# Layer-1 gate and left projections moved from split high/low matmuls to plain fp32 matmuls, with the split buffers, semaphores and helper steps removed

A Trainium2 kernel in raw Bass, reviewed for correctness before it was run.

## The reference

~~~python
import numpy as np
import jax
import jax.numpy as jnp
def _softmax(x, axis=-1):
    return jax.nn.softmax(x, axis=axis)
def _gelu(x):
    return jax.nn.gelu(x, approximate=True)
def _silu(x):
    return jax.nn.silu(x)
def _sigmoid(x):
    return jax.nn.sigmoid(x)
def _layernorm(x, axis=-1, eps=1e-05):
    m = jnp.mean(x, axis=axis, keepdims=True)
    v = jnp.var(x, axis=axis, keepdims=True)
    return (x - m) / jnp.sqrt(v + eps)
def _scatter_add(tgt, idx, src, axis=0):
    return tgt.at[idx].add(src)
def _segment_sum(src, seg, n):
    return jax.ops.segment_sum(src, seg, n)
kernel_name = 'mk_conv_seq_d2_conv_nhwc128_r4_410a8e'
def setup_inputs(seed: int=0):
    np.random.seed(seed)
    _w = jnp.asarray
    def _rec_inputs():
        import jax
        import jax.numpy as jnp
        _gk = jax.random.key(seed)
        x = -0.000125 + 0.9999 * jax.random.normal(jax.random.fold_in(_gk, 1), (1, 128, 128, 32), jnp.float32)
        return x
    x = _rec_inputs()
    def _L0_conv_setup():
        import jax, jax.numpy as jnp
        import numpy as np
        EPS = 1e-05
        def _layernorm(x, w, b):
            m = jnp.mean(x, axis=-1, keepdims=True)
            v = jnp.mean(jnp.square(x - m), axis=-1, keepdims=True)
            return (x - m) * jax.lax.rsqrt(v + EPS) * w + b
        key = jax.random.key(seed)
        ks = jax.random.split(key, 8)
        N, S, Z, E = (1, 128, 32, 32)
        scale = 0.02
        return {'pair_repr': jax.random.normal(ks[0], (N, S, S, Z), dtype=jnp.float32), 'ln1_w': jnp.ones((Z,), jnp.float32), 'ln1_b': jnp.zeros((Z,), jnp.float32), 'left1': jax.random.normal(ks[1], (Z, E), jnp.float32) * scale, 'left2': jax.random.normal(ks[2], (Z, E), jnp.float32) * scale, 'right1': jax.random.normal(ks[3], (Z, E), jnp.float32) * scale, 'right2': jax.random.normal(ks[4], (Z, E), jnp.float32) * scale, 'ln2_w': jnp.ones((E,), jnp.float32), 'ln2_b': jnp.zeros((E,), jnp.float32), 'out_w': jax.random.normal(ks[5], (E, Z), jnp.float32) * scale, 'gate': jax.random.normal(ks[6], (Z, Z), jnp.float32) * scale}
    _L0_conv_all = _L0_conv_setup()
    _L0_conv_in = {k: v for k, v in _L0_conv_all.items() if k in ('ln1_w', 'ln1_b', 'left1', 'left2', 'right1', 'right2', 'ln2_w', 'ln2_b', 'out_w', 'gate')}
    del _L0_conv_all
    def _L1_conv_setup():
        import jax, jax.numpy as jnp
        import numpy as np
        LN_EPS = 1e-05
        def _layer_norm(x, scale, bias):
            mu = jnp.mean(x, axis=-1, keepdims=True)
            var = jnp.mean(jnp.square(x - mu), axis=-1, keepdims=True)
            return (x - mu) * jax.lax.rsqrt(var + LN_EPS) * scale + bias
        key = jax.random.key(seed)
        ks = jax.random.split(key, 8)
        B, N, C, H = (1, 96, 32, 32)
        s_in = 1.0 / np.sqrt(C)
        s_h = 1.0 / np.sqrt(H)
        return {'pair': jax.random.normal(ks[0], (B, N, N, C), jnp.float32), 'W_left': jax.random.normal(ks[1], (C, H), jnp.float32) * s_in, 'b_left': jnp.zeros((H,), jnp.float32), 'W_right': jax.random.normal(ks[2], (C, H), jnp.float32) * s_in, 'b_right': jnp.zeros((H,), jnp.float32), 'W_gate': jax.random.normal(ks[3], (C, H), jnp.float32) * s_in, 'b_gate': jnp.zeros((H,), jnp.float32), 'W_eq': jax.random.normal(ks[4], (C, H), jnp.float32) * s_in, 'b_eq': jnp.zeros((H,), jnp.float32), 'W_out': jax.random.normal(ks[5], (H, C), jnp.float32) * s_h, 'b_out': jnp.zeros((C,), jnp.float32), 'ln_scale': jnp.ones((C,), jnp.float32), 'ln_bias': jnp.zeros((C,), jnp.float32)}
    _L1_conv_all = _L1_conv_setup()
    _L1_conv_in = {k: v for k, v in _L1_conv_all.items() if k in ('W_left', 'b_left', 'W_right', 'b_right', 'W_gate', 'b_gate', 'W_eq', 'b_eq', 'W_out', 'b_out', 'ln_scale', 'ln_bias')}
    del _L1_conv_all
    return {'x': x, 'L0_conv_ln1_w': _L0_conv_in['ln1_w'], 'L0_conv_ln1_b': _L0_conv_in['ln1_b'], 'L0_conv_left1': _L0_conv_in['left1'], 'L0_conv_left2': _L0_conv_in['left2'], 'L0_conv_right1': _L0_conv_in['right1'], 'L0_conv_right2': _L0_conv_in['right2'], 'L0_conv_ln2_w': _L0_conv_in['ln2_w'], 'L0_conv_ln2_b': _L0_conv_in['ln2_b'], 'L0_conv_out_w': _L0_conv_in['out_w'], 'L0_conv_gate': _L0_conv_in['gate'], 'L1_conv_W_left': _L1_conv_in['W_left'], 'L1_conv_b_left': _L1_conv_in['b_left'], 'L1_conv_W_right': _L1_conv_in['W_right'], 'L1_conv_b_right': _L1_conv_in['b_right'], 'L1_conv_W_gate': _L1_conv_in['W_gate'], 'L1_conv_b_gate': _L1_conv_in['b_gate'], 'L1_conv_W_eq': _L1_conv_in['W_eq'], 'L1_conv_b_eq': _L1_conv_in['b_eq'], 'L1_conv_W_out': _L1_conv_in['W_out'], 'L1_conv_b_out': _L1_conv_in['b_out'], 'L1_conv_ln_scale': _L1_conv_in['ln_scale'], 'L1_conv_ln_bias': _L1_conv_in['ln_bias']}
def reference(x, L0_conv_ln1_w, L0_conv_ln1_b, L0_conv_left1, L0_conv_left2, L0_conv_right1, L0_conv_right2, L0_conv_ln2_w, L0_conv_ln2_b, L0_conv_out_w, L0_conv_gate, L1_conv_W_left, L1_conv_b_left, L1_conv_W_right, L1_conv_b_right, L1_conv_W_gate, L1_conv_b_gate, L1_conv_W_eq, L1_conv_b_eq, L1_conv_W_out, L1_conv_b_out, L1_conv_ln_scale, L1_conv_ln_bias):
    import jax
    import jax.numpy as jnp
    def _L0_conv_ref(pair_repr, ln1_w, ln1_b, left1, left2, right1, right2, ln2_w, ln2_b, out_w, gate):
        import jax, jax.numpy as jnp
        import numpy as np
        EPS = 1e-05
        def _layernorm(x, w, b):
            m = jnp.mean(x, axis=-1, keepdims=True)
            v = jnp.mean(jnp.square(x - m), axis=-1, keepdims=True)
            return (x - m) * jax.lax.rsqrt(v + EPS) * w + b
        residual = pair_repr
        x = _layernorm(pair_repr, ln1_w, ln1_b)
        left = jax.nn.sigmoid(x @ left1) * (x @ left2)
        right = jax.nn.sigmoid(x @ right1) * (x @ right2)
        p = jnp.einsum('nsre,nkre->nske', left, right)
        p = _layernorm(p, ln2_w, ln2_b)
        g = jax.nn.sigmoid(jnp.einsum('nsrz,zy->nsry', x, gate))
        q = jnp.einsum('nrse,ez->nsrz', p, out_w) * g
        return residual + q
    def _L1_conv_ref(pair, W_left, b_left, W_right, b_right, W_gate, b_gate, W_eq, b_eq, W_out, b_out, ln_scale, ln_bias):
        import jax, jax.numpy as jnp
        import numpy as np
        LN_EPS = 1e-05
        def _layer_norm(x, scale, bias):
            mu = jnp.mean(x, axis=-1, keepdims=True)
            var = jnp.mean(jnp.square(x - mu), axis=-1, keepdims=True)
            return (x - mu) * jax.lax.rsqrt(var + LN_EPS) * scale + bias
        left = pair @ W_left + b_left
        right = pair @ W_right + b_right
        gate = jax.nn.sigmoid(pair @ W_gate + b_gate)
        left = left + (pair @ W_eq + b_eq)
        right_sum = jnp.sum(right, axis=2, keepdims=True)
        out = left * right_sum
        out = out * gate
        out = out @ W_out + b_out
        return _layer_norm(out + pair, ln_scale, ln_bias)
    def _gn(v, G=32, eps=1e-05):
        B_, H_, W_, C_ = v.shape
        g = v.reshape(B_, H_, W_, G, C_ // G)
        m = jnp.mean(g, axis=(1, 2, 4), keepdims=True)
        s = jnp.var(g, axis=(1, 2, 4), keepdims=True)
        return ((g - m) / jnp.sqrt(s + eps)).reshape(v.shape)
    def _ln_c(v, eps=1e-06):
        m = jnp.mean(v, axis=-1, keepdims=True)
        s = jnp.var(v, axis=-1, keepdims=True)
        return (v - m) / jnp.sqrt(s + eps)
    def _ln_t(v, eps=1e-05):
        m = jnp.mean(v, axis=-1, keepdims=True)
        s = jnp.var(v, axis=-1, keepdims=True)
        return (v - m) / jnp.sqrt(s + eps)
    def _to_tokens(v):
        B_, H_, W_, C_ = v.shape
        return v.reshape(B_, H_ * W_, C_)
    def _from_tokens(t, like):
        return t.reshape(like.shape)
    x = _L0_conv_ref(x, L0_conv_ln1_w, L0_conv_ln1_b, L0_conv_left1, L0_conv_left2, L0_conv_right1, L0_conv_right2, L0_conv_ln2_w, L0_conv_ln2_b, L0_conv_out_w, L0_conv_gate)
    x = _L1_conv_ref(x, L1_conv_W_left, L1_conv_b_left, L1_conv_W_right, L1_conv_b_right, L1_conv_W_gate, L1_conv_b_gate, L1_conv_W_eq, L1_conv_b_eq, L1_conv_W_out, L1_conv_b_out, L1_conv_ln_scale, L1_conv_ln_bias)
    return x
_drawn_inputs = setup_inputs
def setup_inputs(seed=0):
    import zlib
    import numpy as np
    out = dict(_drawn_inputs(seed))
    spreads = {'L0_conv_ln1_w': (1.0, 0.57),
     'L0_conv_ln1_b': (0.0, 0.1),
     'L0_conv_ln2_w': (1.0, 0.6),
     'L0_conv_ln2_b': (0.0, 0.1),
     'L1_conv_b_left': (0.0, 0.1),
     'L1_conv_b_right': (0.0, 0.1),
     'L1_conv_b_gate': (0.0, 0.27),
     'L1_conv_b_eq': (0.0, 0.1),
     'L1_conv_b_out': (0.0, 0.8),
     'L1_conv_ln_scale': (1.0, 0.2),
     'L1_conv_ln_bias': (0.0, 0.1)}
    factors = {'L0_conv_left1': 5.885, 'L0_conv_right1': 8.0, 'L0_conv_gate': 8.0}
    for name, (base, spread) in spreads.items():
        noise = np.random.default_rng([zlib.crc32(name.encode()), seed]).standard_normal(out[name].shape)
        drawn = base * np.exp(spread * noise) if base else spread * noise
        out[name] = jnp.asarray(drawn.astype(out[name].dtype))
    for name, factor in factors.items():
        out[name] = (out[name] * factor).astype(out[name].dtype)
    return out
~~~

## The kernel before

This version passed the check below.

Parts that the change does not touch are left out, as marked.

~~~python
import concourse.bass as bass
from concourse import mybir
from contextlib import ExitStack
P = 128
CH = 32
GRP = P // CH
CHUNKS = 8
SPC = P // CHUNKS
COLS = SPC * CH
BLK = COLS // P
EPS = 1e-5
MATS = ["left1", "right1", "left2", "right2", "gate0", "out0", "wleft", "weq", "wgate", "wright", "wout"]
VECS = ["ln1_w", "ln1_b", "ln2_w", "ln2_b", "b_left", "b_eq", "b_right", "b_gate", "b_out"]
ROWS = ["ln_scale", "ln_bias"]
SUMS1 = [(0, 8), (8, 16), (16, 32), (32, 48), (48, 64), (64, 96), (96, 112), (112, 128)]
ROOTS1 = [(0, 8), (8, 16), (16, 32), (32, 48), (48, 64), (64, 96), (96, 128)]
TURNS = [(0, 8), (8, 16)] + [(16 * n, 16 * n + 16) for n in range(1, 8)]
OWN_CENTRE = 1
WARM_UP = 10
SPLIT_FROM = 2
LOW_POOL = [2, 3]
LOW_DVE = [c for c in range(SPLIT_FROM, CHUNKS) if c not in LOW_POOL]
POOL_SQ = 5
FIRST2 = 3 * SPC
GATE0_BANK = [0, 1, 3, 4, 5, 6, 7, 3]
GATES_FIRST = 2
ROOTS3 = [(0, 2), (2, 4), (4, 6), (6, 7), (7, 8)]
ROOT3_AT = {5: 0, 7: 1, 9: 2}
SCALE_AT = {6: [0], 7: [1], 8: [2], 9: [3]}
BIAS_AT = {7: [0], 8: [1], 9: [2, 3]}
def holding(ranges, s):
    return next(n for n, (lo, hi) in enumerate(ranges) if lo <= s < hi)
def pair_layers(nc, x, weights, rows, out):
    fp32, fp32r = mybir.dt.float32, mybir.dt.float32r
    ALU, ACT, AX = mybir.AluOpType, mybir.ActivationFunctionType, mybir.AxisListType
# ... lines 36 to 38 left out
    with ExitStack() as ctx:
        def sb(name, shape, dt=fp32):
            return ctx.enter_context(nc.sbuf_tensor(name, shape, dt))
        def sem(name):
            return ctx.enter_context(nc.semaphore(name))
# ... lines 44 to 48 left out
        lr_blk = sb("lr_blk", [P, GRP, 4, CH])
        lr_high = sb("lr_high", [P, GRP, 4, CH], fp32r)
        lr_low = sb("lr_low", [P, GRP, 4, CH], fp32r)
        gate0_blk = sb("gate0_blk", [P, P])
        out0_raw_blk = sb("out0_raw_blk", [P, P])
        out0_scaled = sb("out0_scaled", [P, CH])
        out0_blk = sb("out0_blk", [P, P])
        q_bias = sb("q_bias", [P, 1])
        leq = sb("leq", [P, CH])
        leq_blk = sb("leq_blk", [P, P])
        centre_scaled = sb("centre_scaled", [P, P])
        wout_scaled = sb("wout_scaled", [P, P])
        leq_bias = sb("leq_bias", [P, 1])
        gate1_bias = sb("gate1_bias", [P, 1])
        gate1_blk = sb("gate1_blk", [P, P])
        proj_high = sb("proj_high", [P, 2, P], fp32r)
        proj_low = sb("proj_low", [P, 2, P], fp32r)
        right_blk = sb("right_blk", [P, P])
        right_bias = sb("right_bias", [P, 1])
        wout_mean = sb("wout_mean", [P, 1])
        wout_c = sb("wout_c", [P, CH])
        wout_blk = sb("wout_blk", [P, P])
        x_tok = sb("x_tok", [P, P, CH])
        xc = sb("xc", [P, P, CH])
        sq = sb("sq", [P, P, CH])
        xnT = sb("xnT", [P, CHUNKS, COLS])
        xn_high = sb("xn_high", [P, 3, COLS], fp32r)
        xn_low = sb("xn_low", [P, 3, COLS], fp32r)
        sig_lr = sb("sig_lr", [P, 3, COLS])
        lr = sb("lr", [P, 2 * CH, P])
        p_sb = sb("p_sb", [P, CH, P])
        acc_p = sb("acc_p", [P, 4, P])
        acc_q = sb("acc_q", [P, 2, 4, P])
        gT = sb("gT", [P, CHUNKS, COLS])
        st = sb("st", [P, 3, P])
        sums1 = sb("sums1", [P, 4, P])
        std = sb("std", [P, 3, P])
        rstd = sb("rstd", [P, 3, P])
        eps = sb("eps", [P, 1])
        scratch = sb("scratch", [P, 1])
        t_tok = sb("t_tok", [P, 2, SPC, CH])
        tT = sb("tT", [P, 2, COLS])
        u = sb("u", [P, 2, COLS])
        x1T = sb("x1T", [P, 3, COLS])
        x1_high, x1_low = xn_high, xn_low
        x1_sum = sb("x1_sum", [P, CHUNKS, BLK])
        rsum = sb("rsum", [P, CHUNKS, BLK])
        sig1 = sb("sig1", [P, 2, COLS])
        o_a = sb("o_a", [P, 2, COLS])
        oT = sb("oT", [P, 2, COLS])
        p_sq = sq[:].rearrange("p s c -> p (s c)").rearrange("p (e s) -> p e s", s=P)
        y = lr[:, 0:CH, :].rearrange("p f s -> p (f s)").rearrange("p (s c) -> p s c", c=CH)
        yn = lr[:, CH:2 * CH, :].rearrange("p f s -> p (f s)").rearrange("p (s c) -> p s c", c=CH)
        bank = ctx.enter_context(nc.psum_tensor("bank", [P, 8, COLS], fp32))
        def vec(name):
            i = len(MATS) * CH + VECS.index(name)
            return w_rep[:, i:i + 1]
        def mat(name):
            i = MATS.index(name) * CH
            return w_rep[:, i:i + CH]
        x_in = [sem(f"x_in{b}") for b in range(len(SUMS1))]
        w_in, r_in, x_out = sem("w_in"), sem("r_in"), sem("x_out")
        zeroed, consts, blocks, centre_ready = sem("zeroed"), sem("consts"), sem("blocks"), sem("centre_ready")
        out0_scaled_ready, wprod, out0_ready = sem("out0_scaled_ready"), sem("wprod"), sem("out0_ready")
        wout_centred = sem("wout_centred")
        sum1, minus1, sumsq1, diff1 = sem("sum1"), sem("minus1"), sem("sumsq1"), sem("diff1")
        mean1, centred1_pool, squared1 = sem("mean1"), sem("centred1_pool"), sem("squared1")
        var1, root1, rstd1 = sem("var1"), sem("root1"), sem("rstd1")
        xn_ready, xn_pool = sem("xn_ready"), sem("xn_pool")
        lr_blk_ready, centre0 = sem("lr_blk_ready"), sem("centre0")
        step, eps_set, warm = sem("step"), sem("eps_set"), sem("warm")
        proj_split, x1_high_ready, x1_low_ready = sem("proj_split"), sem("x1_high_ready"), sem("x1_low_ready")
        lr_high_ready = sem("lr_high_ready")
        lr_split, xn_high_ready = sem("lr_split"), sem("xn_high_ready")
        xn_low_pool, xn_low_dve = sem("xn_low_pool"), sem("xn_low_dve")
        bo_ps, biases = sem("bo_ps"), sem("biases")
        xnT_ps, xnT_ready = sem("xnT_ps"), sem("xnT_ready")
        lr_ps, lr_sig, lr_ready = sem("lr_ps"), sem("lr_sig"), sem("lr_ready")
        tri_ps, p_ready, psq_ready = sem("tri_ps"), sem("p_ready"), sem("psq_ready")
        squares_pool, var2, root2, rstd2 = sem("squares_pool"), sem("var2"), sem("root2"), sem("rstd2")
        pool_step = sem("pool_step")
        g_ps, g_ready = sem("g_ps"), sem("g_ready")
        t0_ready, t_ready, tT_ps, tT_ready = sem("t0_ready"), sem("t_ready"), sem("tT_ps"), sem("tT_ready")
        q_ps, xT_ps, x1_ready = sem("q_ps"), sem("xT_ps"), sem("x1_ready")
        rs_ps, rs_ready, l_ps, g1_ps, sig1_ready = (
            sem("rs_ps"), sem("rs_ready"), sem("l_ps"), sem("g1_ps"), sem("sig1_ready"))
        oa_ready, oT_ready = sem("oa_ready"), sem("oT_ready")
        y_ps, y_ready, ysq_ready = sem("y_ps"), sem("y_ready"), sem("ysq_ready")
# ... lines 137 to 140 left out
        TT, Q, XT, L, G, RS, Y = 0, 1, 2, 3, 4, 5, 6
        SCALED = Q
        def low_bits(engine, c, done):
            return engine.tensor_tensor(xn_low[:, c % 3], xnT[:, c], xn_high[:, c % 3],
                                        ALU.subtract).then_inc(done, 1)
        block = ctx.enter_context(nc.Block())
        @block.sync
        def _(sp):
            for b, (lo, hi) in enumerate(SUMS1):
                sp.dma_start(x_tok[:, lo:hi, :], x_tok_dram[:, lo:hi, :]).then_inc(x_in[b], 16)
            for c in range(CHUNKS - 1):
# ... lines 152 to 157 left out
            sp.wait_ge(x_out, 16 * CHUNKS)
        @block.gpsimd
        def _(pool):
            nc.gpsimd.memset(mask[:], 0.0).then_inc(zeroed, 1)
            nc.gpsimd.memset(ident[:], 0.0).then_inc(zeroed, 1)
            pool.wait_ge(zeroed, 2)
            nc.gpsimd.affine_select(out=ident[:], in_=ident[:], compare_op=ALU.not_equal, fill=1.0,
                                    base=0, pattern=[[-1, P]], channel_multiplier=1).then_inc(consts, 1)
            for g in range(GRP):
                pool.wait_ge(consts, 1 + g)
                nc.gpsimd.memset(mask[g * CH:(g + 1) * CH, g, :], 1.0).then_inc(consts, 1)
            def centre(b):
                lo, hi = SUMS1[b]
                pool.wait_ge(mean1, b + 1)
                nc.gpsimd.tensor_tensor(xc[:, lo:hi, :], x_tok[:, lo:hi, :],
                                        sums1[:, 0:1, lo:hi].rearrange("p a s -> p s a")
                                        .to_broadcast([P, hi - lo, CH]),
                                        ALU.subtract).then_inc(centred1_pool, 1)
            def normalise1(n):
                lo, hi = TURNS[n]
                pool.wait_ge(rstd1, holding(ROOTS1, lo) + 1)
                pool.wait_ge(centred1_pool, holding(SUMS1, lo) + 1 - OWN_CENTRE)
                nc.gpsimd.tensor_tensor(xc[:, lo:hi, :], xc[:, lo:hi, :],
                                        rstd[:, 0:1, lo:hi].rearrange("p a s -> p s a").to_broadcast([P, hi - lo, CH]),
                                        ALU.mult).then_inc(xn_pool, 1)
            def block_diagonal(dst, src):
                nc.gpsimd.tensor_tensor(dst.rearrange("p (g c) -> p g c", g=GRP),
                                        src.rearrange("p (a c) -> p a c", a=1).to_broadcast([P, GRP, CH]),
                                        mask[:], ALU.mult).then_inc(blocks, 1)
            def low(c):
                pool.wait_ge(xn_high_ready, c - SPLIT_FROM + 1)
                low_bits(nc.gpsimd, c, xn_low_pool)
            pool.wait_ge(consts, 5)
            pool.wait_ge(w_in, 16)
            nc.gpsimd.tensor_scalar(out0_scaled[:], mat("out0"), vec("ln2_w"), None, ALU.mult
                                    ).then_inc(out0_scaled_ready, 1)
            block_diagonal(out0_raw_blk[:], mat("out0"))
            nc.gpsimd.tensor_tensor(lr_blk[:],
                                    w_rep[:, 0:4 * CH].rearrange("p (a m c) -> p a m c", a=1, m=4)
                                    .to_broadcast([P, GRP, 4, CH]),
# ... lines 198 to 211 left out
            block_diagonal(gate0_blk[:], mat("gate0"))
            nc.gpsimd.tensor_tensor(leq[:], mat("wleft"), mat("weq"), ALU.add).then_inc(pool_step, 1)
            nc.gpsimd.tensor_tensor(leq_bias[:], vec("b_left"), vec("b_eq"), ALU.add).then_inc(pool_step, 1)
            pool.wait_ge(pool_step, 2)
            block_diagonal(leq_blk[:], leq[:])
            block_diagonal(gate1_blk[:], mat("wgate"))
            block_diagonal(right_blk[:], mat("wright"))
            pool.wait_ge(wout_centred, 1)
            block_diagonal(wout_blk[:], wout_c[:])
            pool.wait_ge(r_in, 16)
            pool.wait_ge(blocks, 6)
            for dst, blk in ((centre_scaled, centre_blk), (wout_scaled, wout_blk)):
                nc.gpsimd.tensor_tensor(dst[:].rearrange("p (g c) -> p g c", g=GRP),
                                        blk[:].rearrange("p (g c) -> p g c", g=GRP),
                                        row_rep[:, 0:1, :].to_broadcast([P, GRP, CH]),
                                        ALU.mult).then_inc(out_scaled, 1)
            for n, blk in enumerate((leq_blk, gate1_blk)):
                nc.gpsimd.tensor_copy(proj_high[:, n], blk[:]).then_inc(proj_split, 1)
            pool.wait_ge(proj_split, 2)
            for n, blk in enumerate((leq_blk, gate1_blk)):
                nc.gpsimd.tensor_tensor(proj_low[:, n], blk[:], proj_high[:, n],
                                        ALU.subtract).then_inc(proj_split, 1)
            for b in range(1, POOL_SQ):
                pool.wait_ge(psq_ready, b + 1)
                if b > 1:
                    pool.wait_ge(pool_step, 2 + b - 1)
                prev = p_sq[:, 0:4, :] if b == 1 else acc_q[:, 0]
                nc.gpsimd.tensor_tensor(acc_q[:, 0], prev, p_sq[:, 4 * b:4 * b + 4, :],
                                        ALU.add).then_inc(pool_step if b < POOL_SQ - 1 else squares_pool, 1)
            def normalise2(c):
                s = slice(c * SPC, (c + 1) * SPC)
                pool.wait_ge(rstd2, 1 if c * SPC < FIRST2 else 2)
                if c >= 2:
                    pool.wait_ge(tT_ps, c - 1)
                nc.gpsimd.tensor_tensor(t_tok[:, c % 2], p_sb[:, :, s].rearrange("p e s -> p s e"),
                                        rstd[:, 1:2, s].rearrange("p a s -> p s a").to_broadcast([P, SPC, CH]),
                                        ALU.mult).then_inc(t_ready, 1)
            def low1(c):
                pool.wait_ge(x1_high_ready, c + 1)
                if c >= 2:
                    pool.wait_ge(l_ps, c - 1)
                nc.gpsimd.tensor_tensor(x1_low[:, c % 2], x1T[:, c % 3], x1_high[:, c % 2],
                                        ALU.subtract).then_inc(x1_low_ready, 1)
            def times_right(c):
                pool.wait_ge(oa_ready, c + 1)
                pool.wait_ge(rs_ready, c // 2 + 1)
                if c >= 2:
                    pool.wait_ge(y_ps, c - 1)
                nc.gpsimd.tensor_tensor(oT[:, c % 2].rearrange("p (b k) -> p b k", b=BLK),
                                        o_a[:, c % 2].rearrange("p (b k) -> p b k", b=BLK),
                                        rsum[:, c:c + 1, :].rearrange("p a b -> p b a").to_broadcast([P, BLK, P]),
                                        ALU.mult).then_inc(oT_ready, 1)
            def bias3(c):
                s = slice(c * SPC, (c + 1) * SPC)
                pool.wait_ge(scaled, c + 1)
                nc.gpsimd.tensor_tensor(sq[:, s, :], yn[:, s, :], row_rep[:, 1:2, :].to_broadcast([P, SPC, CH]),
                                        ALU.add).then_inc(final, 1)
            normalise2(1)
            for i in range(CHUNKS + 2):
                if i >= 3 and i % 2:
                    times_right(i - 3)
                if 0 <= i - 1 < CHUNKS:
                    low1(i - 1)
                if i >= 3 and i % 2:
                    times_right(i - 2)
                if i + 2 < CHUNKS:
                    normalise2(i + 2)
                for c in BIAS_AT.get(i, []):
                    bias3(c)
            for c in range(4, CHUNKS - 1):
                bias3(c)
        @block.scalar
        def _(act):
            act.dma_start(w_rep[:], weights.rearrange("(a p) n -> a p n", a=1).to_broadcast([GRP, CH, n_w])
                          ).then_inc(w_in, 16)
            act.dma_start(row_rep[:], rows.rearrange("(a v) c -> a v c", a=1).to_broadcast([P, len(ROWS), CH])
                          ).then_inc(r_in, 16)
            def square1(b):
                lo, hi = SUMS1[b]
                act.wait_ge(x_in[b], 16)
                nc.scalar.activation(sq[:, lo:hi, :], x_tok[:, lo:hi, :], ACT.Square).then_inc(squared1, 1)
            def root(layer, lo, hi, done):
                nc.scalar.activation(std[:, layer, lo:hi], st[:, layer, lo:hi], ACT.Sqrt, scale=1.0 / CH,
                                     bias=eps[:]).then_inc(done, 1)
            def root1_of(b):
                lo, hi = ROOTS1[b]
                act.wait_ge(var1, holding(SUMS1, hi - 1) + 1)
                root(0, lo, hi, root1)
            def affine1(n):
                lo, hi = TURNS[n]
                c, cols = lo // SPC, slice(lo % SPC * CH, ((hi - 1) % SPC + 1) * CH)
                act.wait_ge(xnT_ps, n + 1)
                nc.scalar.activation(xnT[:, c, cols], bank[:, n % 2, cols], ACT.Identity, bias=vec("ln1_b"),
                                     scale=vec("ln1_w")).then_inc(xnT_ready, 1)
                if c >= SPLIT_FROM:
                    act.wait_ge(xnT_ready, n + 1)
                    nc.scalar.activation(xn_high[:, c % 3], xnT[:, c], ACT.Copy).then_inc(xn_high_ready, 1)
            def sigmoid_lr(c, h):
                j = 2 * c + h
                act.wait_ge(lr_ps, j + 1)
                if j >= 3:
                    act.wait_ge(lr_ready, j - 2)
                lo = 2 + 2 * (j % 3)
                src = bank[:, lo:lo + 2].rearrange("p b (s f) -> p (b s) f", f=4 * CH)
                nc.scalar.activation(sig_lr[:, j % 3].rearrange("p (s f) -> p s f", f=2 * CH),
                                     src[:, :, 0:2 * CH], ACT.Sigmoid).then_inc(lr_sig, 1)
            act.wait_ge(eps_set, 1)
            nc.scalar.activation(std[:, 0, 0:1], eps[:], ACT.Sqrt).then_inc(warm, 1)
            act.wait_ge(warm, 1)
            square1(0)
            square1(1)
            root1_of(0)
            square1(2)
            act.wait_ge(w_in, 16)
            affine1(0)
            root1_of(1)
# ... lines 328 to 332 left out
            square1(5)
            act.wait_ge(lr_blk_ready, 1)
            nc.scalar.activation(lr_high[:], lr_blk[:], ACT.Copy).then_inc(lr_high_ready, 1)
            affine1(2)
            root1_of(4)
# ... lines 338 to 350 left out
            for b in range(8):
                act.wait_ge(tri_ps, b + 1)
                src = bank[:, b].rearrange("p (e s) -> p e s", e=4)
                nc.scalar.activation(p_sb[:, 4 * b:4 * b + 4, :], src, ACT.Copy).then_inc(p_ready, 1)
                nc.scalar.activation(p_sq[:, 4 * b:4 * b + 4, :], src, ACT.Square).then_inc(psq_ready, 1)
            def gate0(c):
                act.wait_ge(g_ps, c + 1)
                nc.scalar.activation(gT[:, c], bank[:, GATE0_BANK[c]], ACT.Sigmoid).then_inc(g_ready, 1)
            for c in range(GATES_FIRST):
                gate0(c)
            act.wait_ge(var2, 1)
            root(1, 0, FIRST2, root2)
            def evacuate_tT(c):
                act.wait_ge(tT_ps, c + 1)
                if c >= 2:
                    act.wait_ge(q_ps, c - 1)
                nc.scalar.activation(tT[:, c % 2], bank[:, TT], ACT.Copy).then_inc(tT_ready, 1)
            def high1(c):
                act.wait_ge(x1_ready, BLK * (c + 1))
                if c >= 2:
                    act.wait_ge(l_ps, c - 1)
                nc.scalar.activation(x1_high[:, c % 2], x1T[:, c % 3], ACT.Copy).then_inc(x1_high_ready, 1)
            def sums_of_right(m):
                act.wait_ge(rs_ps, m + 1)
                nc.scalar.activation(rsum[:, 2 * m:2 * m + 2].rearrange("p c b -> p (c b)"),
                                     bank[:, RS, 0:2 * BLK], ACT.Identity,
                                     bias=right_bias[:]).then_inc(rs_ready, 1)
            def gate1(c):
                act.wait_ge(g1_ps, c + 1)
                if c >= 2:
                    act.wait_ge(oa_ready, c - 1)
                nc.scalar.activation(sig1[:, c % 2], bank[:, G], ACT.Sigmoid, bias=gate1_bias[:]
                                     ).then_inc(sig1_ready, 1)
            def evacuate_y(c):
                s = slice(c * SPC, (c + 1) * SPC)
                src = bank[:, Y + c % 2].rearrange("p (s c) -> p s c", c=CH)
                act.wait_ge(y_ps, c + 1)
                nc.scalar.activation(sq[:, s, :], src, ACT.Square).then_inc(ysq_ready, 1)
                nc.scalar.activation(y[:, s, :], src, ACT.Copy).then_inc(y_ready, 1)
            def root3_of(b):
                act.wait_ge(var3, ROOTS3[b][1])
                root(2, ROOTS3[b][0] * SPC, ROOTS3[b][1] * SPC, root3)
            for i in range(CHUNKS + 3):
                if i < CHUNKS:
                    evacuate_tT(i)
                if i == 1:
                    act.wait_ge(var2, 2)
                    root(1, FIRST2, P, root2)
                    for c in range(GATES_FIRST, 5):
                        gate0(c)
                if i == 2:
                    for c in range(5, CHUNKS):
                        gate0(c)
                    act.wait_ge(biases, 3)
                if i >= 3 and i % 2 and i - 2 < CHUNKS:
                    sums_of_right((i - 3) // 2)
                if 0 <= i - 1 < CHUNKS:
                    high1(i - 1)
                if 0 <= i - 2 < CHUNKS:
                    gate1(i - 2)
                if i in ROOT3_AT:
                    root3_of(ROOT3_AT[i])
                if 0 <= i - 3 < CHUNKS:
                    evacuate_y(i - 3)
                if i in ROOT3_AT and i <= CHUNKS:
                    nc.scalar.activation(scratch[:], eps[:], ACT.Sigmoid)
            for b in range(len(ROOT3_AT), len(ROOTS3)):
                root3_of(b)
            s = slice(P - SPC, P - SPC // 2)
            act.wait_ge(last_half, 1)
            act.dma_start(out_tok_dram[:, s, :], sq[:, s, :]).then_inc(half_out, 16)
            act.wait_ge(half_out, 16)
        @block.vector
        def _(dve):
# ... lines 425 to 480 left out
            nc.vector.tensor_tensor(xc[:, lo:hi, :], x_tok[:, lo:hi, :],
                                    sums1[:, 0:1, lo:hi].rearrange("p a s -> p s a").to_broadcast([P, hi - lo, CH]),
                                    ALU.subtract).then_inc(centre0, 1)
            add_x(1)
            inverse1(0)
# ... lines 486 to 523 left out
            variance1(5, 5)
            nc.vector.tensor_tensor(lr_low[:], lr_blk[:], lr_high[:], ALU.subtract).then_inc(lr_split, 1)
            inverse1(5)
            for c in range(CHUNKS):
# ... lines 528 to 550 left out
            dve.wait_ge(blocks, 5)
            nc.vector.tensor_tensor(leq_bias[:], leq_bias[:], bank[:, 1, 0:1], ALU.subtract).then_inc(biases, 1)
            nc.vector.tensor_tensor(gate1_bias[:], vec("b_gate"), bank[:, 1, 1:2], ALU.subtract).then_inc(biases, 1)
            link(nc.vector.tensor_tensor(right_bias[:], vec("b_right"), bank[:, 1, 2:3], ALU.subtract))
            nc.vector.tensor_scalar(right_bias[:], right_bias[:], float(P), None, ALU.mult).then_inc(biases, 1)
# ... lines 556 to 605 left out
            def residual0(c):
# ... lines 607 to 613 left out
                for j in range(BLK):
                    b = slice(j * P, (j + 1) * P)
                    nc.vector.scalar_tensor_tensor(out=x1T[:, c % 3, b], in0=bank[:, XT, b], scalar=vec("b_out"),
                                                   in1=u[:, c % 2, b], op0=ALU.add, op1=ALU.add,
                                                   accum_out=x1_sum[:, c, j:j + 1]).then_inc(x1_ready, 1)
            def gated1(c):
                dve.wait_ge(l_ps, c + 1)
                dve.wait_ge(sig1_ready, c + 1)
                if c >= 2:
# ... lines 623 to 677 left out
            for h in (lo, lo + SPC // 2):
                normalise3(7, h, h + SPC // 2)
            for n, h in enumerate((lo, lo + SPC // 2)):
                dve.wait_ge(scaled, CHUNKS + n)
                nc.vector.tensor_tensor(sq[:, h:h + SPC // 2, :], yn[:, h:h + SPC // 2, :],
                                        row_rep[:, 1:2, :].to_broadcast([P, SPC // 2, CH]), ALU.add
                                        ).then_inc(last_half, 1)
        @block.tensor
        def _(pe):
            def transpose_xn(n):
                lo, hi = TURNS[n]
                if n < OWN_CENTRE:
                    pe.wait_ge(xn_ready, n + 1)
                else:
                    pe.wait_ge(xn_pool, n + 1 - OWN_CENTRE)
                if n >= 2:
                    pe.wait_ge(xnT_ready, n - 1)
                for s in range(lo, hi, GRP):
                    k = s % SPC * CH
                    last = nc.tensor.transpose(bank[:, n % 2, k:k + P],
                                               xc[:, s:s + GRP, :].rearrange("p s c -> p (s c)"), ident[:])
                last.then_inc(xnT_ps, 1)
            def project_lr(c, h):
# ... lines 701 to 710 left out
                for n in range(2):
                    if j == 1 and n == 1:
                        transpose_xn(2)
                    k = 2 * h + n
                    b, cols = 2 + 2 * (j % 3) + n, slice(k * P, (k + 1) * P)
                    if c < SPLIT_FROM:
                        last = nc.tensor.matmul(bank[:, b], xnT[:, c, cols],
                                                lr_blk[:].rearrange("p g m c -> p (g m c)"), start=True, stop=True)
                        continue
                    high, low = (w[:].rearrange("p g m c -> p (g m c)") for w in (lr_high, lr_low))
                    nc.tensor.matmul(bank[:, b], xn_high[:, c % 3, cols], high, start=True, stop=False)
                    nc.tensor.matmul(bank[:, b], xn_high[:, c % 3, cols], low, start=False, stop=False)
                    last = nc.tensor.matmul(bank[:, b], xn_low[:, c % 3, cols], high, start=False, stop=True)
                last.then_inc(lr_ps, 1)
            pe.wait_ge(consts, 5)
            for _ in range(WARM_UP):
                nc.tensor.matmul(bank[:, 6, 0:P], ident[:], ident[:], start=True, stop=True)
            pe.wait_ge(centre_ready, 1)
            pe.wait_ge(out0_scaled_ready, 1)
            nc.tensor.matmul(bank[:, 7, 0:CH], centre_blk[:], out0_scaled[:], start=True, stop=True)
            pe.wait_ge(blocks, 1)
            nc.tensor.matmul(bank[:, 7, CH:CH + 1], out0_raw_blk[:], vec("ln2_b"), start=True, stop=True
                             ).then_inc(wprod, 1)
            transpose_xn(0)
# ... lines 735 to 747 left out
            pe.wait_ge(xnT_ready, len(TURNS))
            for n, blk in enumerate((leq_blk, gate1_blk, right_blk)):
                last = nc.tensor.matmul(bank[:, 1, n:n + 1], blk[:], vec("b_out"), start=True, stop=True)
            last.then_inc(bo_ps, 1)
            pe.wait_ge(lr_ready, 2 * CHUNKS)
            for e in range(CH):
                if e == 4:
                    pe.wait_ge(biases, 3)
                last = nc.tensor.matmul(bank[:, e // 4, (e % 4) * P:(e % 4 + 1) * P], lr[:, e, :], lr[:, CH + e, :],
                                        start=True, stop=True)
                if e % 4 == 3:
                    last.then_inc(tri_ps, 1)
            def project_gate0(c):
                b = GATE0_BANK[c]
                pe.wait_ge(psq_ready, b + 1)
                if b in GATE0_BANK[:c]:
                    pe.wait_ge(g_ready, GATE0_BANK.index(b) + 1)
                nc.tensor.matmul(bank[:, b], gate0_blk[:], xnT[:, c], start=True, stop=True).then_inc(g_ps, 1)
            def transpose_x(c):
                if c:
                    pe.wait_ge(x1_ready, BLK * c)
                else:
                    pe.wait_ge(psq_ready, XT + 1)
                for j in range(BLK):
                    s = c * SPC + j * GRP
                    last = nc.tensor.transpose(bank[:, XT, j * P:(j + 1) * P],
                                               x_tok[:, s:s + GRP, :].rearrange("p s c -> p (s c)"), ident[:])
                last.then_inc(xT_ps, 1)
# ... lines 776 to 779 left out
            def transpose_t(c):
                if c == 0:
                    pe.wait_ge(t0_ready, 1)
                else:
                    pe.wait_ge(t_ready, c)
                pe.wait_ge(tT_ready, c) if c else pe.wait_ge(g_ready, TT + 1)
                for j in range(BLK):
                    last = nc.tensor.transpose(bank[:, TT, j * P:(j + 1) * P],
                                               t_tok[:, c % 2, j * GRP:(j + 1) * GRP, :].rearrange("p s c -> p (s c)"),
                                               ident[:])
                last.then_inc(tT_ps, 1)
            def project_q(c):
                pe.wait_ge(tT_ready, c + 1)
                if c:
                    pe.wait_ge(x1_ready, BLK * (c - 1) + 1)
                else:
                    pe.wait_ge(g_ready, Q + 1)
                nc.tensor.matmul(bank[:, Q], out0_blk[:], tT[:, c % 2], start=True, stop=True).then_inc(q_ps, 1)
                if c:
                    transpose_x(c)
            def project_sums(m):
                pe.wait_ge(x1_ready, 2 * BLK * (m + 1))
                pe.wait_ge(rs_ready, m) if m else pe.wait_ge(g_ready, GATE0_BANK.index(RS) + 1)
                nc.tensor.matmul(bank[:, RS, 0:2 * BLK], right_blk[:],
                                 x1_sum[:, 2 * m:2 * m + 2].rearrange("p c b -> p (c b)"), start=True, stop=True
                                 ).then_inc(rs_ps, 1)
            def project_split(c, b, n, done):
                nc.tensor.matmul(bank[:, b], proj_high[:, n], x1_high[:, c % 2], start=True, stop=False)
                nc.tensor.matmul(bank[:, b], proj_low[:, n], x1_high[:, c % 2], start=False, stop=False)
                pe.wait_ge(x1_low_ready, c + 1)
                nc.tensor.matmul(bank[:, b], proj_high[:, n], x1_low[:, c % 2], start=False, stop=True
                                 ).then_inc(done, 1)
            def project_1(c):
                pe.wait_ge(x1_high_ready, c + 1)
                if c:
                    pe.wait_ge(sig1_ready, c)
                else:
                    pe.wait_ge(proj_split, 4)
                project_split(c, G, 1, g1_ps)
                if c:
                    pe.wait_ge(oa_ready, c)
                else:
                    pe.wait_ge(g_ready, CHUNKS)
                project_split(c, L, 0, l_ps)
            def centre_y(c):
                b = Y + c % 2
                if c >= 2:
                    pe.wait_ge(y_ready, c - 1)
                elif c == 0:
                    pe.wait_ge(g_ready, CHUNKS)
                for j in range(BLK):
                    k = slice(j * P, (j + 1) * P)
                    nc.tensor.matmul(bank[:, b, k], x1T[:, c % 3, k], centre_blk[:], start=j == 0, stop=False,
                                     skip_group_check=True)
            def project_y(c):
                b = Y + c % 2
                pe.wait_ge(oT_ready, c + 1)
                for j in range(BLK):
                    k = slice(j * P, (j + 1) * P)
                    last = nc.tensor.matmul(bank[:, b, k], oT[:, c % 2, k], wout_blk[:], start=False,
                                            stop=j == BLK - 1, skip_group_check=True)
                last.then_inc(y_ps, 1)
            def project_scaled(c):
                for n, (lhs, rhs) in enumerate(((x1T[:, c % 3], centre_scaled), (oT[:, c % 2], wout_scaled))):
                    for j in range(BLK):
                        k = slice(j * P, (j + 1) * P)
                        last = nc.tensor.matmul(bank[:, SCALED + c % 2, k], lhs[:, k], rhs[:],
                                                start=n == 0 and j == 0, stop=n == 1 and j == BLK - 1,
                                                skip_group_check=True)
                last.then_inc(ys_ps, 1)
            for i in range(CHUNKS + 3):
# ... lines 851 to 856 left out
                if i == 2:
                    project_gate0(7)
                if i >= 3 and i % 2 and i - 2 < CHUNKS:
                    project_sums((i - 3) // 2)
                if 0 <= i - 3 < CHUNKS:
# ... lines 862 to 866 left out
            pe.wait_ge(out_scaled, 2)
            pe.wait_ge(x1_ready, BLK * CHUNKS)
            project_scaled(CHUNKS - 2)
            project_scaled(CHUNKS - 1)
def kernel(**inputs):
# ... lines 872 to 885 left out
    }
    nc = _bacc.Bacc("TRN2", target_bir_lowering=False, num_devices=1)
    args = [nc.dram_tensor(n, v.shape, _mybir.dt.from_np(v.dtype), kind="ExternalInput").ap()
            for n, v in arrays.items()]
    args.append(nc.dram_tensor("out", a["x"].shape, _mybir.dt.float32, kind="ExternalOutput").ap())
# ... lines 891 to 894 left out
~~~

## The change

The second layer's gate and left projections no longer split `x1T` and the weight blocks into fp32r high and low parts. Each projection becomes one fp32 matmul that reads `x1T[:, c % 3]` against `gate1_blk` or `leq_blk`. The ScalarE rounding step, the GpSimd subtraction step, the split weights and their semaphores are removed, which shortens the per-chunk chain and frees SBUF. `project_1` now waits directly on `x1_ready`.

~~~diff
--- before.py
+++ after.py
@@ -60,10 +60,8 @@
         wout_scaled = sb("wout_scaled", [P, P])
         leq_bias = sb("leq_bias", [P, 1])
         gate1_bias = sb("gate1_bias", [P, 1])
         gate1_blk = sb("gate1_blk", [P, P])
-        proj_high = sb("proj_high", [P, 2, P], fp32r)
-        proj_low = sb("proj_low", [P, 2, P], fp32r)
         right_blk = sb("right_blk", [P, P])
         right_bias = sb("right_bias", [P, 1])
         wout_mean = sb("wout_mean", [P, 1])
         wout_c = sb("wout_c", [P, CH])
@@ -89,9 +87,8 @@
         t_tok = sb("t_tok", [P, 2, SPC, CH])
         tT = sb("tT", [P, 2, COLS])
         u = sb("u", [P, 2, COLS])
         x1T = sb("x1T", [P, 3, COLS])
-        x1_high, x1_low = xn_high, xn_low
         x1_sum = sb("x1_sum", [P, CHUNKS, BLK])
         rsum = sb("rsum", [P, CHUNKS, BLK])
         sig1 = sb("sig1", [P, 2, COLS])
         o_a = sb("o_a", [P, 2, COLS])
@@ -116,9 +113,8 @@
         var1, root1, rstd1 = sem("var1"), sem("root1"), sem("rstd1")
         xn_ready, xn_pool = sem("xn_ready"), sem("xn_pool")
         lr_blk_ready, centre0 = sem("lr_blk_ready"), sem("centre0")
         step, eps_set, warm = sem("step"), sem("eps_set"), sem("warm")
-        proj_split, x1_high_ready, x1_low_ready = sem("proj_split"), sem("x1_high_ready"), sem("x1_low_ready")
         lr_high_ready = sem("lr_high_ready")
         lr_split, xn_high_ready = sem("lr_split"), sem("xn_high_ready")
         xn_low_pool, xn_low_dve = sem("xn_low_pool"), sem("xn_low_dve")
         bo_ps, biases = sem("bo_ps"), sem("biases")
@@ -224,14 +220,8 @@
                 nc.gpsimd.tensor_tensor(dst[:].rearrange("p (g c) -> p g c", g=GRP),
                                         blk[:].rearrange("p (g c) -> p g c", g=GRP),
                                         row_rep[:, 0:1, :].to_broadcast([P, GRP, CH]),
                                         ALU.mult).then_inc(out_scaled, 1)
-            for n, blk in enumerate((leq_blk, gate1_blk)):
-                nc.gpsimd.tensor_copy(proj_high[:, n], blk[:]).then_inc(proj_split, 1)
-            pool.wait_ge(proj_split, 2)
-            for n, blk in enumerate((leq_blk, gate1_blk)):
-                nc.gpsimd.tensor_tensor(proj_low[:, n], blk[:], proj_high[:, n],
-                                        ALU.subtract).then_inc(proj_split, 1)
             for b in range(1, POOL_SQ):
                 pool.wait_ge(psq_ready, b + 1)
                 if b > 1:
                     pool.wait_ge(pool_step, 2 + b - 1)
@@ -245,14 +235,8 @@
                     pool.wait_ge(tT_ps, c - 1)
                 nc.gpsimd.tensor_tensor(t_tok[:, c % 2], p_sb[:, :, s].rearrange("p e s -> p s e"),
                                         rstd[:, 1:2, s].rearrange("p a s -> p s a").to_broadcast([P, SPC, CH]),
                                         ALU.mult).then_inc(t_ready, 1)
-            def low1(c):
-                pool.wait_ge(x1_high_ready, c + 1)
-                if c >= 2:
-                    pool.wait_ge(l_ps, c - 1)
-                nc.gpsimd.tensor_tensor(x1_low[:, c % 2], x1T[:, c % 3], x1_high[:, c % 2],
-                                        ALU.subtract).then_inc(x1_low_ready, 1)
             def times_right(c):
                 pool.wait_ge(oa_ready, c + 1)
                 pool.wait_ge(rs_ready, c // 2 + 1)
                 if c >= 2:
@@ -269,11 +253,8 @@
             normalise2(1)
             for i in range(CHUNKS + 2):
                 if i >= 3 and i % 2:
                     times_right(i - 3)
-                if 0 <= i - 1 < CHUNKS:
-                    low1(i - 1)
-                if i >= 3 and i % 2:
                     times_right(i - 2)
                 if i + 2 < CHUNKS:
                     normalise2(i + 2)
                 for c in BIAS_AT.get(i, []):
@@ -364,13 +345,8 @@
                 act.wait_ge(tT_ps, c + 1)
                 if c >= 2:
                     act.wait_ge(q_ps, c - 1)
                 nc.scalar.activation(tT[:, c % 2], bank[:, TT], ACT.Copy).then_inc(tT_ready, 1)
-            def high1(c):
-                act.wait_ge(x1_ready, BLK * (c + 1))
-                if c >= 2:
-                    act.wait_ge(l_ps, c - 1)
-                nc.scalar.activation(x1_high[:, c % 2], x1T[:, c % 3], ACT.Copy).then_inc(x1_high_ready, 1)
             def sums_of_right(m):
                 act.wait_ge(rs_ps, m + 1)
                 nc.scalar.activation(rsum[:, 2 * m:2 * m + 2].rearrange("p c b -> p (c b)"),
                                      bank[:, RS, 0:2 * BLK], ACT.Identity,
@@ -403,10 +379,8 @@
                         gate0(c)
                     act.wait_ge(biases, 3)
                 if i >= 3 and i % 2 and i - 2 < CHUNKS:
                     sums_of_right((i - 3) // 2)
-                if 0 <= i - 1 < CHUNKS:
-                    high1(i - 1)
                 if 0 <= i - 2 < CHUNKS:
                     gate1(i - 2)
                 if i in ROOT3_AT:
                     root3_of(ROOT3_AT[i])
@@ -802,26 +776,18 @@
                 pe.wait_ge(rs_ready, m) if m else pe.wait_ge(g_ready, GATE0_BANK.index(RS) + 1)
                 nc.tensor.matmul(bank[:, RS, 0:2 * BLK], right_blk[:],
                                  x1_sum[:, 2 * m:2 * m + 2].rearrange("p c b -> p (c b)"), start=True, stop=True
                                  ).then_inc(rs_ps, 1)
-            def project_split(c, b, n, done):
-                nc.tensor.matmul(bank[:, b], proj_high[:, n], x1_high[:, c % 2], start=True, stop=False)
-                nc.tensor.matmul(bank[:, b], proj_low[:, n], x1_high[:, c % 2], start=False, stop=False)
-                pe.wait_ge(x1_low_ready, c + 1)
-                nc.tensor.matmul(bank[:, b], proj_high[:, n], x1_low[:, c % 2], start=False, stop=True
-                                 ).then_inc(done, 1)
             def project_1(c):
-                pe.wait_ge(x1_high_ready, c + 1)
+                pe.wait_ge(x1_ready, BLK * (c + 1))
                 if c:
                     pe.wait_ge(sig1_ready, c)
-                else:
-                    pe.wait_ge(proj_split, 4)
-                project_split(c, G, 1, g1_ps)
+                nc.tensor.matmul(bank[:, G], gate1_blk[:], x1T[:, c % 3], start=True, stop=True).then_inc(g1_ps, 1)
                 if c:
                     pe.wait_ge(oa_ready, c)
                 else:
                     pe.wait_ge(g_ready, CHUNKS)
-                project_split(c, L, 0, l_ps)
+                nc.tensor.matmul(bank[:, L], leq_blk[:], x1T[:, c % 3], start=True, stop=True).then_inc(l_ps, 1)
             def centre_y(c):
                 b = Y + c % 2
                 if c >= 2:
                     pe.wait_ge(y_ready, c - 1)
~~~

## The check

The check is the build for the chip, then a run in the instruction-level simulator with its race detector on. The run must end, and the outputs must be finite and agree with the reference within bounds. The ways it can end:

A. it passes
B. a data race: two accesses to the same memory (SBUF, PSUM or DRAM) that nothing orders, a PSUM bank conflict among them
C. a semaphore race: a wait that different increments can meet, or an increment or clear that is not ordered with a wait and can change what the wait sees
D. deadlock or hang: instructions wait on each other for ever, whether the build finds the cycle, the simulator stops, or the run times out
E. NaN or inf turns up in an output or on the way
F. wrong values: finite, but they differ from the reference by more than the check allows
G. a read of memory that was never written or still holds another tile's data, or an access out of bounds
H. the build refuses the kernel: no space, an operand or instruction that the hardware rules do not allow, or a check of the builder such as low-precision accumulation
I. the chip stops the program with an error

## The review, before the run

The removed waits only loosen the schedule, so the main risk is an ordering that one of them carried silently.

**PSUM bank G (4), first trip: least trusted.** `GATE0_BANK = [0, 1, 3, 4, 5, 6, 7, 3]`, so `gate0(3)` on ScalarE reads bank 4. That is the bank `project_1(0)` overwrites through `bank[:, G]`.

- Before: `project_1(0)` waited `x1_high_ready >= 1`. ScalarE ran `high1(0)` in trip 1, after `for c in range(GATES_FIRST, 5): gate0(c)`. The wait therefore proved that `gate0(2..4)` had finished.
- After: for c = 0 the only wait before the G matmul is `pe.wait_ge(x1_ready, BLK * (c + 1))`, that is 4. VectorE raises it, and chunk 0 should need only gate 0. The `sig1_ready` wait is skipped. `pe.wait_ge(g_ready, CHUNKS)` stands after the G matmul and covers only L.

Other TensorE waits might imply `g_ready >= 4`. `project_1(0)` must follow `project_gate0(7)` in trip 2, or its `g_ready >= 8` wait could never be met.

- `project_gate0(7)` reuses bank 3 and waits `GATE0_BANK.index(3) + 1 = 3`, one short of `gate0(3)`.
- `transpose_t(2)` waits `tT_ready >= 2`. ScalarE raises that in `evacuate_tT(1)`, before gates 2 to 4.
- - `t_ready >= 2` comes from `normalise2(2)`, which waits only for `rstd2 >= 1` and `tT_ps >= 1`.
- `project_q(1)` needs `tT_ready >= 2` and `x1_ready >= 4`.

The loop head on TensorE is hidden. If it ran `project_q(2)` in trip 2, `tT_ready >= 3` would cover gate 3. The stages argue for `project_q(i - 1)`: the removed `high1(i - 1)` and `low1(i - 1)` consumed chunk i−1 in trip i. Three `x1T` slots also fit a life from trip c+1 to c+3.

Under that alignment, ScalarE's read and TensorE's write of bank 4 are unordered. The Trainium skill's PSUM page says such an overlap on one bank and quadrant is a collision that hardware does not arbitrate. In time, `gate0(3)` probably ends during `project_gate0(7)`, so values may survive, but an ordering check should still object.

**Bank G, later trips.** `sig1_ready >= c` orders the previous read. Safe.

**Bank L (3).** c = 0 waits `g_ready >= 8`; later trips wait `oa_ready >= c`. Safe.

**`leq_blk`, `gate1_blk`.** The `bo_ps` matmuls read both earlier on TensorE, so their GpSimd writes must already be ordered there. Losing `proj_split` does no harm.

**`x1T` ready.** Four increments per chunk from VectorE alone; the wait is 4(c+1). Counts match.

**`x1T` reuse.** TensorE now reads it in `project_1(c)`, before `centre_y(c)` and `project_y(c)` of the same chunk finish. Any reuse wait that protects those reads should also protect this one. The last two chunks are never overwritten, so `project_scaled` is safe.

**`wout_blk`, `oT`.** `oT_ready` comes from GpSimd after its own `blocks >= 6` wait, so removing `x1_low_ready` loses nothing.

**GpSimd loop.** `times_right(i - 3)` and `times_right(i - 2)` now run back to back under the same odd-trip condition. Each still runs once for c = 0..7, and the `y_ps` waits are met by earlier trips. No cycle found.

**ScalarE writes.** `tT`, `sig1`, `rsum` and `sq` each keep their own waits; none relied on `high1`.

**Semaphores.** `g1_ps` and `l_ps` still rise once per chunk. The visible uses of the removed names are gone.

**Numerics and legality.** fp32 with 128×128 stationary and 512 moving columns fills exactly one bank, the same form as `project_gate0`. Accuracy does not fall. Nothing new is read unwritten.

Chances: A 0.19, B 0.73, C 0.01, D 0.02, E 0.01, F 0.02, G 0.01, H 0.01, I 0.00.

Forecast: B

## The result

The version failed with a data race.

~~~text
PsumBankConflict: PSUM bank conflict (core 0): PE WRITE(bank) and the earlier Activation READ(bank) both use PSUM bank 4, partitions 0-31, and nothing orders them: the earlier instruction is Activation instruction #74 and engine PE is only synchronized with Activation instructions through #73. Two engines may not access one 2048-byte PSUM bank within the same 32-partition quadrant at the same time, reads included and whether or not their bytes overlap (here partitions 0-127 on Activation and 0-127 on PE): the bank is one single-ported RAM per partition and the hardware does not arbitrate. On trn2 the NEFF runs to completion and NRT reports TRAINIUM_NC_ERROR_TYPE_PSUM_COLLISION (NRT_EXEC_COMPLETED_WITH_ERR, code 1004), a colliding read can return corrupted data and a colliding Activation or DVE write is mostly dropped; measured for every pairing of a PE write, an Activation read or write and a DVE read or write in one block, clean across quadrants and across banks. Order the two with a semaphore wait, or put them on different banks. (neuron-cc's scheduler fences such pairs, in a pass concourse does not run; Tile serializes the accesses to each PSUM bank.)
Prior Instruction I-382 : ACT Activation wait:S[g_ps]>=4 out=[dt.float32@gT_set+1536:[[4096, 128], [1, 512]]] in=[dt.float32@bank_set+2048:[[4096, 128], [1, 512]], 0, 1, 0] func=ActivationFunctionType.Sigmoid  update:S[g_ready]++1
Current Instruction I-1175 :  PE Matmult wait:S[x1_ready]>=4 out=[dt.float32@bank_set+2048:[[4096, 128], [1, 512]]] in=[dt.float32@x1T_set:[[1536, 128], [1, 512]], dt.float32@gate1_blk_set:[[128, 128], [1, 128]]] start_tensor_calc=True stop_tensor_calc=True tile_size=(128, 128) tile_position=(0, 0)  update:S[g1_ps]++1
~~~

## The repair

A later version passed the same check. Against the failing version:

~~~diff
--- before.py
+++ after.py
@@ -775,18 +775,20 @@
                 pe.wait_ge(x1_ready, 2 * BLK * (m + 1))
                 pe.wait_ge(rs_ready, m) if m else pe.wait_ge(g_ready, GATE0_BANK.index(RS) + 1)
                 nc.tensor.matmul(bank[:, RS, 0:2 * BLK], right_blk[:],
                                  x1_sum[:, 2 * m:2 * m + 2].rearrange("p c b -> p (c b)"), start=True, stop=True
                                  ).then_inc(rs_ps, 1)
             def project_1(c):
                 pe.wait_ge(x1_ready, BLK * (c + 1))
                 if c:
                     pe.wait_ge(sig1_ready, c)
+                else:
+                    pe.wait_ge(g_ready, GATE0_BANK.index(G) + 1)
                 nc.tensor.matmul(bank[:, G], gate1_blk[:], x1T[:, c % 3], start=True, stop=True).then_inc(g1_ps, 1)
                 if c:
                     pe.wait_ge(oa_ready, c)
                 else:
                     pe.wait_ge(g_ready, CHUNKS)
                 nc.tensor.matmul(bank[:, L], leq_blk[:], x1T[:, c % 3], start=True, stop=True).then_inc(l_ps, 1)
             def centre_y(c):
                 b = Y + c % 2
                 if c >= 2:
~~~

## Why

**The two instructions.** The message names both sides, and their operands place them in the code.

- The earlier one is a ScalarE Sigmoid that reads `bank_set+2048`. A bank holds 512 fp32 columns, so this is bank 4. It writes `gT_set+1536`, which is chunk 1536 / 512 = 3, and it waits `g_ps >= 4`. It is therefore `gate0(3)`, since `GATE0_BANK[3]` is 4.
- The later one is a TensorE matmul with `x1T_set` at offset 0 and `gate1_blk`. It waits `x1_ready >= 4` and raises `g1_ps`. It is `project_1(0)`, writing `bank[:, G]` with G = 4.

**How the order was lost.** Before the change, `project_1(0)` began with `pe.wait_ge(x1_high_ready, c + 1)`.

ScalarE raised that semaphore in `high1(0)`, in its trip i = 1. In the same trip the code first runs `for c in range(GATES_FIRST, 5): gate0(c)`, which is gates 2, 3 and 4. So the old wait also proved that bank 4 had been read, although its name speaks only of `x1_high`.

The change replaced it with `pe.wait_ge(x1_ready, BLK * (c + 1))`, which VectorE raises in `residual0`. For c = 0 the `sig1_ready` wait is skipped, and the former `else` branch (`proj_split`) went away with the split weights. `pe.wait_ge(g_ready, CHUNKS)` comes only after the G matmul, so it comes too late for bank G.

**Why the message stops at #73.** `project_1(0)` must follow `project_gate0(7)` on TensorE, because its later wait for `g_ready >= 8` needs that projection. `project_gate0(7)` reuses bank 3 and waits `GATE0_BANK.index(3) + 1 = 3`, which covers gates 0 to 2. In ScalarE's code `gate0(2)` stands directly before `gate0(3)`. "Through #73", with `gate0(3)` as #74, fits that wait exactly. The result also shows that no wait in the left-out TensorE lines ahead of the G matmul reached further.

**The repair.** The effective lines are the new `else:` and `pe.wait_ge(g_ready, GATE0_BANK.index(G) + 1)`. `GATE0_BANK.index(4)` is 3, so the wait is `g_ready >= 4`. In the printed lines only `gate0` raises `g_ready`, once per gate and in order, so the fourth increment is the completion of `gate0(3)`.

This is a cure. TensorE now waits for the very read that it must not overlap. It adds no new dependency cycle: in ScalarE's code `gate0(3)` stands before `gate1(0)`, the step that waits for the G matmul, and the repaired version ran to its end. Later trips need nothing, because `sig1_ready >= c` covers the previous Sigmoid's read of G.

These lines are the whole difference between the failing and the passing version, so this one wait was enough. The rest of the change has nothing to do with the failure: the fp32 matmuls, the removed GpSimd steps and the back-to-back `times_right` calls. All of it stands unchanged in the version that passed. Moving `pe.wait_ge(g_ready, CHUNKS)` above the G matmul should also order the pair, at the price of a longer wait (not run).

**Not settled.** The report shows missing order. It does not show whether the read and the write overlap in time, or whether any value came out wrong. The position of the `project_1` call inside the TensorE loop is not visible. Which wait set the limit at #73 is inferred from the count.

## On a chip

It could do real harm: the Trainium skill's PSUM page states that a TensorE write and a ScalarE read on the same bank and 32-partition quadrant at once are not arbitrated, that the run ends with error 1004, and that the reader mostly gets wrong data. Here that would corrupt `gT[:, 3]`, the gate for chunk 3. Whether the two accesses meet in time on a chip is not shown; nothing in the code prevents it.

## The review in hindsight

The review was right in letter, cause and place. The deciding step was to ask what the deleted `x1_high_ready` wait had proved beyond its name. It read ScalarE's program order ("after `for c in range(GATES_FIRST, 5): gate0(c)`") and then tested the visible TensorE waits that might imply `g_ready >= 4`. Its count for `project_gate0(7)`, "one short of `gate0(3)`", matches the message's #73 against #74.

It handled the hidden loop head openly: it named an alignment that would have saved the code (`project_q(2)` in trip 2) and gave reasons against it.

One remark is weak: "`gate0(3)` probably ends during `project_gate0(7)`". `project_gate0(7)` cannot start before `gate0(2)` completes, but when each really starts depends on further waits, and no duration was worked out for either. The forecast did not rest on it.

A shorter route was also open. The first second-phase users of the other gate banks are guarded by a wait on `g_ready`: `g_ready, TT + 1`, `g_ready, Q + 1`, `GATE0_BANK.index(RS) + 1`, and `CHUNKS` for L and, in `centre_y(0)`, for the two Y banks. The first write to G had no such wait in the printed lines.

## What to carry to other kernels

When a change deletes a producer step and its semaphore, list everything the engine had already done, in program order, when it raised that semaphore; each wait on it may have been ordering those earlier accesses too. Check the first trip of a loop separately wherever a bank passes from an earlier phase to a new one, because the steady-state wait is often skipped there. PSUM must be guarded by bank and quadrant, and an earlier read by another engine must be ordered, by a wait that covers it, before the first matmul that reuses its bank.
